# A change to a kernel

A Trainium2 kernel in raw Bass. Each change is traced through the code before it is run; then its result is given, and at the end why.

## The inputs

From the reference program:

~~~python
kernel_name = 'mk_conv_attn_hybrid_d4_conv_nchw128_9806b4'
~~~

The reference program's inputs, by name, type and shape:

~~~text
x: float32 [4, 128, 64, 64]
L0_conv_w_value: float32 [128, 128]
L0_conv_b_value: float32 [128]
L0_conv_w_off: float32 [128, 256]
L0_conv_b_off: float32 [256]
L0_conv_w_out: float32 [128, 128]
L0_conv_b_out: float32 [128]
L0_conv_bn_gamma: float32 [128]
L0_conv_bn_beta: float32 [128]
L0_conv_bn_mean: float32 [128]
L0_conv_bn_var: float32 [128]
L1_conv_lin1_w: float32 [128, 128]
L1_conv_lin1_b: float32 [128]
L1_conv_dw_w: float32 [128, 1, 3, 3]
L1_conv_dw_b: float32 [128]
L1_conv_fc_in_w: float32 [128, 32]
L1_conv_mam_in_w: float32 [2, 32, 257]
L1_conv_mam_conv_w: float32 [2, 192, 4]
L1_conv_mam_conv_b: float32 [2, 192]
L1_conv_mam_dt_bias: float32 [2, 1]
L1_conv_mam_A_log: float32 [2, 1]
L1_conv_mam_D: float32 [2, 1]
L1_conv_mam_norm_w: float32 [2, 64]
L1_conv_mam_out_w: float32 [2, 64, 32]
L1_conv_fc_out_w: float32 [32, 128]
L1_conv_bn_g: float32 [128]
L1_conv_bn_b: float32 [128]
L1_conv_conv4_w: float32 [128, 128]
L1_conv_conv4_b: float32 [128]
L2_attn_theta_attn: float32 [8]
L2_attn_phi_ffn: float32 [8]
L2_attn_w1: float32 [2048, 8]
L2_attn_b1: float32 [2048]
L2_attn_w2: float32 [128, 2048]
L2_attn_b2: float32 [128]
L2_attn_gamma1: float32 [128]
L2_attn_beta1: float32 [128]
L2_attn_gamma2: float32 [128]
L2_attn_beta2: float32 [128]
L2_ffn_router_w: float32 [128, 8]
L2_ffn_router_b: float32 [8]
L2_ffn_expert_w: float32 [8, 128, 128]
L2_ffn_expert_b: float32 [8, 128]
L3_attn_W1: float32 [256, 16]
L3_attn_b1: float32 [16]
L3_attn_w2: float32 [16, 1]
L3_attn_b2: float32 [1]
L3_ffn_router_w: float32 [128, 8]
L3_ffn_router_b: float32 [8]
L3_ffn_expert_w: float32 [8, 128, 128]
L3_ffn_expert_b: float32 [8, 128]
~~~

## The kernel

This version passes the check below. Parts that the changes do not touch are left out, as marked.

~~~python
from contextlib import ExitStack, contextmanager
import numpy as np
import concourse.bass as bass
from concourse import mybir
F32 = mybir.dt.float32
BF16 = mybir.dt.bfloat16
I32 = mybir.dt.int32
U32 = mybir.dt.uint32
ACT = mybir.ActivationFunctionType
ALU = mybir.AluOpType
AX = mybir.AxisListType
P = 128
NB, HH, WW = 4, 64, 64
L = HH * WW
NT = L // P
BANK = 512
NEG = -1.0e30
G, K, OM = 8, 9, 32
# ... lines 19 to 25 left out
    before = p[:, None] <= p[None, :]
# ... lines 27 to 50 left out
    def sem(name, start=1):
        used.append(nc.alloc_semaphore(tag + name))
        if start:
            nc.gpsimd.sem_inc(used[-1], start)
        return used[-1]
# ... lines 56 to 59 left out
    def __init__(self, eng, sem, base=0):
        self.eng, self.sem, self.base, self.n = eng, sem, base, 0
# ... lines 62 to 106 left out
def deform_near(nc, d, X, C, far_flag):
    tag = "near_"
    with stage_semaphores(nc, tag) as sem, ExitStack() as ctx:
        def sb(name, shape, dt=F32):
            return ctx.enter_context(nc.sbuf_tensor(tag + name, shape, dt))
# ... lines 112 to 117 left out
        D, at = {}, 0
# ... lines 119 to 652 left out
        def _(t):
# ... lines 654 to 719 left out
            def spread_shift(U, k):
# ... lines 721 to 725 left out
                for s in range(2):
                    for h in range(2):
                        o = 64 * ((h + s) % 2)
                        last = t.matmul(wp[o:o + 64, r, s, :], e[64 * h:64 * h + 36, :], PP[64 * h:64 * h + 36, n % PR_, s * BANK:(s + 1) * BANK],
                                        start=True, stop=True, tile_position=(64 * h, o))
# ... lines 731 to 781 left out
def deform_wide(nc, d, X, consts):
# ... lines 783 to 785 left out
    UT = NT // 2
    UN = UT * P
    GK = G * K
    with stage_semaphores(nc, tag) as sem, ExitStack() as ctx:
        def sb(name, shape, dt=F32):
            return ctx.enter_context(nc.sbuf_tensor(tag + name, shape, dt))
        VP = sb("values_padded", [P, 3 * L])
        XN = sb("x_normed", [P, L])
        OMT = sb("offsets_masks", [P, NT * G * OM])
# ... lines 795 to 802 left out
        W = sb("shift_weights", [P, UT * G])
# ... lines 804 to 822 left out
        C, at = dict(consts), 0
# ... lines 824 to 933 left out
        def _(a):
# ... lines 935 to 937 left out
            with a.Fori(0, NB) as b:
# ... lines 939 to 944 left out
                with a.Fori(0, 2) as u:
                    U = b * 2 + u
                    taps = OMT[:, bass.ds(u * UT * G * OM, UT * G * OM)].rearrange("p (a c) -> p a c", c=OM)
                    with a.Fori(D0, D1) as dy:
                        DD = U * ND + dy - D0
                        a.wait_ge(hx_ready, 1 + DD * ND)
                        a.activation(AY[:, :, :, :].rearrange("p t g k -> p (t g) k"), taps[:, :, 1:2 * K:2], ACT.Abs, bias=C["negd"][:, bass.ds(dy, 1)]).then_inc(ay_ready, 1)
# ... lines 952 to 954 left out
                        def hat(dx, r, behind):
                            S = DD * ND + dx - D0
                            a.wait_ge(hx_ready, 1 + S)
                            a.activation(AXX[:, :, :, :].rearrange("p t g k -> p (t g) k"), taps[:, :, 0:2 * K:2], ACT.Abs, bias=C["negd"][:, bass.ds(dx, 1)]).then_inc(ax_ready, 1)
# ... lines 959 to 991 left out
                for j in range(8):
                    if j >= 4:
                        t.wait_ge(val_stored, 1 + b * 8 + j - 3)
                    t.matmul(wp[:, (j % 4) * BANK:(j % 4 + 1) * BANK], WV[:, :], XN[:, j * BANK:(j + 1) * BANK], start=True, stop=True).then_inc(val_ready, 1)
                t.wait_ge(y_ready, 1 + b * 2)
                for j in range(16):
                    if j >= 4:
                        t.wait_ge(om_stored, 1 + b * 16 + j - 3)
                    for i in range(2):
                        last = t.matmul(acc[:, (j % 4) * BANK + i * G * OM:(j % 4) * BANK + (i + 1) * G * OM], XN[:, (2 * j + i) * P:(2 * j + i + 1) * P], WF[:, :], start=True, stop=True)
                    last.then_inc(offs_ready, 1)
                with t.Fori(0, 2) as u:
                    U = b * 2 + u
                    t.wait_ge(om_stored, 1 + b * 16 + 16)
                    t.wait_ge(val_stored, 1 + b * 8 + 8)
                    t.wait_ge(y_ready, 1 + U)
                    for q in range(4):
                        t.matmul(acc[:, q * BANK:(q + 1) * BANK], ZR[:, 0:P], ZR[:, :], start=True, stop=False)
                    with t.Fori(D0, D1) as dy:
                        DD = U * ND + dy - D0
                        def spread_weights(dx, h):
                            S = DD * ND + dx - D0
                            t.wait_ge(wide_ready, 1 + S * 2 + h + 1)
                            for i in range(h * UT // 2, (h + 1) * UT // 2):
                                last = t.transpose(wp[:, i * P:(i + 1) * P], WW16[:, i * P:(i + 1) * P], C["ident"])
                            last.then_inc(spread, 1)
                        def add_products(dx, h):
                            S = DD * ND + dx - D0
                            for q in range(2 * h, 2 * h + 2):
                                last = t.matmul(acc[:, q * BANK:(q + 1) * BANK], WO[:, :], PR[:, q * BANK:(q + 1) * BANK], start=False, stop=False)
                            last.then_inc(mm_done, 1)
                        t.wait_ge(prod_ready, 1 + DD * ND * 2)
                        for h in range(2):
                            spread_weights(D0, h)
                        with t.Fori(0, (ND - 1) // 2) as pair:
                            dx = D0 + pair * 2
                            for r in range(2):
                                for h in range(2):
                                    t.wait_ge(prod_ready, 1 + (DD * ND + dx + r - D0) * 2 + h + 1)
                                    spread_weights(dx + r + 1, h)
                                    add_products(dx + r, h)
                        for h in range(2):
                            t.wait_ge(prod_ready, 1 + (DD * ND + ND - 1) * 2 + h + 1)
                            add_products(D1 - 1, h)
                    for q in range(4):
                        last = t.matmul(acc[:, q * BANK:(q + 1) * BANK], ZR[:, 0:P], ZR[:, :], start=False, stop=True)
                    last.then_inc(unit_done, 1)
DM, DI, DC = 32, 64, 4
NC = NT
NJ = L // BANK
QC = BANK // P
RPB = BANK // WW
MAMBA = (("lin1", P), ("conv4", P), ("fc_out", P), ("fc_out_T", P), ("w_in_f", 4 * DI), ("w_in_b", 4 * DI), ("fc_in", DM), ("w_out", DM), ("w_dt", 2),
         ("dw", 9), ("lin1_b", 1), ("dw_b", 1), ("bn_g", 1), ("bn_b", 1), ("conv4_b", 1), ("norm_w", 1), ("dt_bias", 2), ("A_log", 2), ("D", 2), ("conv_b", 3))
MAMBA_TAPS = 2 * 3 * DI
def mamba_rows(w):
    rows = {"lin1": w["lin1_w"], "conv4": w["conv4_w"], "fc_out": np.tile(w["fc_out_w"], (NB, 1)), "fc_out_T": np.tile(w["fc_out_w"].T, (1, NB)),
            "fc_in": w["fc_in_w"], "w_out": w["mam_out_w"].reshape(2 * DI, DM), "dw": w["dw_w"].reshape(P, 9),
            "w_dt": np.tile(w["mam_in_w"][:, :, 4 * DI].T, (NB, 1)), "norm_w": w["mam_norm_w"].reshape(P, 1),
            "conv_b": np.concatenate([w["mam_conv_b"][:, k * DI:(k + 1) * DI].reshape(P, 1) for k in range(3)], axis=1)}
    taps = []
    for dr, n in ((0, "w_in_f"), (1, "w_in_b")):
        a = np.tile(w["mam_in_w"][dr][:, DI:4 * DI], (DC, 1))
        z = np.zeros((P, DI), np.float32)
        z[P - DM:] = w["mam_in_w"][dr][:, 0:DI]
        rows[n] = np.concatenate([a, z], axis=1)
        taps.append(np.repeat(w["mam_conv_w"][dr].T, DM, axis=0))
    for n in ("lin1_b", "dw_b", "bn_g", "bn_b", "conv4_b"):
        rows[n] = w[n].reshape(P, 1)
    for n in ("dt_bias", "A_log", "D"):
        rows[n] = np.broadcast_to(w["mam_" + n].reshape(1, 2), (P, 2))
    return np.concatenate([rows[n] for n, _ in MAMBA] + taps, axis=1)
LN_AND_EXP = 6
def mamba_layer(nc, d, X, C):
    tag = "l1_"
    with stage_semaphores(nc, tag) as sem, ExitStack() as ctx:
        def sb(name, shape, dt=F32):
            return ctx.enter_context(nc.sbuf_tensor(tag + name, shape, dt))
        WP, PAD, OR = WW + 2, DC - 1, HH // 2 + 2
        O1 = sb("lin1_rows", [P, OR * WP])
# ... lines 1072 to 1078 stand in the diff
        HS, HC = sb("states", [P, NC + 2, DI]), sb("state_sum_carried", [P, DI])
        R = sb("decay_steps", [P, 2, QC, P])
        E = sb("decay", [P, 2, BANK])
        CE, YZ, SQ = (sb(n, [P, BANK]) for n in ("C_decayed", "y_gated", "squares"))
        n_w = sum(n for _, n in MAMBA)
        WALL = sb("weights", [P, n_w])
        W, at = {}, 0
        for n, wide in MAMBA:
            W[n] = WALL[:, at:at + wide]
            at += wide
        TAPS = R[:, :, :, :].rearrange("p r c t -> p (r c t)")[:, 0:MAMBA_TAPS]
        M2, DG = sb("gate_weights", [P, P]), sb("D_diag", [P, 2, P])
        ONES, MEAN64 = sb("ones", [P, P]), sb("mean_64", [P, P])
        NEA = sb("minus_exp_A", [P, 2])
        DX, DE = sb("dt_raw", [P, 2, NC]), sb("dt_exp", [P, 2, NC])
        DT, AV, NCS, EL = (sb(n, [P, 2, 2, NC]) for n in ("dt", "decay_log", "minus_decay_sum", "decay_to_end"))
        ECH = sb("chunk_decay", [P, 2, NC])
        ST = sb("stats", [P, NB * NJ, 6])
        MV, SC, SH, GB = sb("bn_mean_var", [P, 2]), sb("bn_scale", [P, 1]), sb("bn_shift", [P, 1]), sb("gate_bias", [P, 1])
        ps = ctx.enter_context(nc.psum_tensor(tag + "sums", [P, 8, BANK], F32))
        CUM, YB, HB = 4, 6, 7
        DTS = ps[:, HB, QC * DI:QC * DI + 2 * NC]
        (loaded, cleared, nea_exp, wprep) = (sem(n) for n in ("loaded", "cleared", "exp_A", "weights_ready"))
        (lin_done, o1_ready, o1_edge, tap_sum, dw_ready, o2_ready, fc_done, s_ready) = (
# ... lines 1103 to 1110 stand in the diff
            sem(n) for n in ("steps_ready", "log_decay", "masked", "decay_in_ready", "decay_ready", "C_decayed", "CB_done", "CB_decayed", "y_done", "y_gated",
                             "squares_ready", "mean_square", "rms_log", "rms_ready", "y_normed", "projected", "scan_stored", "o_done", "stats_ready"))
        (bn_step, bn_var, bn_std, sc_ready, m2_done, m2_ready, gate_done, gate_ready, x_step) = (
            sem(n) for n in ("bn_step", "bn_var", "bn_std", "bn_ready", "gate_weights_done", "gate_weights_ready", "gate_sums", "gate_ready", "x_done"))
        block = ctx.enter_context(nc.Block())
        NBLK = NB * NJ
        A2, P2, TAIL = 9, 17, 18
        STEPS = NBLK + TAIL
        def falling(b):
            return b % 2 == 1
        def block_in(m):
            b, k = divmod(m, NJ)
            return b, (NJ - 1 - k if falling(b) else k)
        def block_out(q):
            b, k = divmod(q, NJ)
            return b, (k if falling(b) else NJ - 1 - k)
        def valid(n):
            return 0 <= n < NBLK
        def turn_of(q):
            b, k = divmod(q, NJ)
            return b * NJ + NJ - 1 - k
        def dt_image(g):
            return g // NJ - 1 if g % NJ == 0 and 1 <= g // NJ <= NB else None
        uses = [("lin", 0, 0), ("lin", 1, 1)]
        turn = 2
        for g in range(STEPS):
            q, m, n = g - P2, g - A2, g - 1
            of_step = [("B", m), ("C", m), ("fc", n), ("out", q - 1), ("lin", g + 2), ("x", m), ("z", m), ("tB", m), ("rms", q), ("bn", q - 1), ("tx", m)]
            if dt_image(g) is not None:
                of_step.append(("ct", dt_image(g)))
            for kind, i in of_step:
                if not valid(i):
                    continue
                if kind in ("rms", "out"):
                    uses.append((kind, i, 3))
                else:
                    turn = (turn + 1) % (4 if g < P2 else 3)
                    uses.append((kind, i, turn))
        BANK_OF = {(kind, i): at for kind, i, at in uses}
        BEFORE = {}
        for x, (kind, i, at) in enumerate(uses):
            same = [y for y in uses[:x] if y[2] == at]
            if same:
                BEFORE[kind, i] = same[-1][0:2]
        EMPTIED = {"lin": o1_ready, "fc": s_ready, "B": b_ready, "C": c_ready, "x": x_ready, "z": z_ready, "tB": bd_ready, "tx": xt_ready,
                   "rms": yn_ready, "out": s2_ready, "bn": st_ready, "ct": ech_ready}
        def bank(kind, i):
            return ps[:, BANK_OF[kind, i], :]
        def cols(a, b, r, c):
            return a[:, b % 2, r, c:c + 1]
        @block.sync
        def _(sp):
            sp.dma_start(WALL[:, :], d["mamba"][:, 0:n_w]).then_inc(loaded, 16)
            sp.dma_start(TAPS, d["mamba"][:, n_w:n_w + MAMBA_TAPS]).then_inc(loaded, 16)
            sp.wait_ge(cleared, 1 + 4)
# ... lines 1166 to 1178 stand in the diff
            pool.memset(S2[:, 0:PAD], 0.0).then_inc(cleared, 1)
            pool.memset(S2[:, PAD + L:], 0.0).then_inc(cleared, 1)
            pool.memset(ONES[:, :], 1.0).then_inc(cleared, 1)
            pool.memset(MEAN64[:, :], 0.0).then_inc(cleared, 1)
            pool.wait_ge(cleared, 1 + 5)
            for r in range(2):
                pool.memset(MEAN64[DI * r:DI * r + DI, DI * r:DI * r + DI], 1.0 / DI).then_inc(cleared, 1)
            pool.wait_ge(wprep, 1 + 1)
            for q in range(NBLK):
                b, j = block_out(q)
                pool.wait_ge(dt_ready, 1 + 2 * b + 2)
                if q:
                    pool.wait_ge(cum_done, 1 + q)
                for r in range(2):
                    pool.tensor_tensor(R[:, r, :, :], C["tri_" + "fb"[r]].unsqueeze(1).to_broadcast([P, QC, P]),
                                       AV[:, b % 2, r, QC * j:QC * j + QC].unsqueeze(2).to_broadcast([P, QC, P]), ALU.mult).then_inc(r_ready, 1)
        @block.vector
        def _(v):
            taps = Chain(v, tap_sum)
            states = Chain(v, h_step)
            def state_sums(m):
                b, j = block_in(m)
                r = 1 if falling(b) else 0
                h, o = slice(DI * r, DI * r + DI), slice(DI - DI * r, P - DI * r)
                chunks = [QC * j + (QC - 1 - i if r else i) for i in range(QC)]
                step = -1 if r else 1
                v.wait_ge(hp_done, 1 + m + 1)
                if m % NJ == 0:
                    states(v.memset(HS[h, 1 + chunks[0], :], 0.0))
                else:
                    before = chunks[0] - step
                    states(v.scalar_tensor_tensor(HS[h, 1 + chunks[0], :], HS[h, 1 + before, :], ECH[h, b % 2, before:before + 1], HC[h, :], ALU.mult, ALU.add))
                for c0, c1 in zip(chunks, chunks[1:]):
                    at = ps[h, HB, (c0 % QC) * DI:(c0 % QC + 1) * DI]
                    states(v.scalar_tensor_tensor(HS[h, 1 + c1, :], HS[h, 1 + c0, :], ECH[h, b % 2, c0:c0 + 1], at, ALU.mult, ALU.add))
                c = chunks[-1]
                if m % NJ == NJ - 1:
                    states(v.memset(HS[o, 1 + c, :], 0.0))
                else:
                    states(v.tensor_copy(HC[h, :], ps[h, HB, (c % QC) * DI:(c % QC + 1) * DI]))
                first = 1 + QC * j + (-1 if r == 0 else 1)
                v.tensor_copy(HS[o, first:first + QC, :].rearrange("p c k -> p (c k)"), ps[o, HB, 0:QC * DI]).then_inc(h_ready, 1)
            def states_back(q):
                b, j = block_out(q)
                r = 0 if falling(b) else 1
                h = slice(DI * r, DI * r + DI)
                step = -1 if r else 1
                chunks = [QC * j + (QC - 1 - i if r else i) for i in range(QC)]
                if q % NJ == 0:
                    v.wait_ge(h_ready, 1 + q + NJ)
                    pairs = list(zip(chunks, chunks[1:]))
                else:
                    pairs = list(zip([chunks[0] - step] + chunks, chunks))
                for c0, c1 in pairs:
                    states(v.scalar_tensor_tensor(HS[h, 1 + c1, :], HS[h, 1 + c0, :], ECH[h, b % 2, c0:c0 + 1], HS[h, 1 + c1, :], ALU.mult, ALU.add))
                v.sem_inc(back_ready, 1)
            def decays(q):
                b, j = block_out(q)
                v.wait_ge(cum_done, 1 + q + 1)
                if q:
                    v.wait_ge(y_done, 1 + q)
                for r in range(2):
                    for c in range(QC):
                        last = v.scalar_tensor_tensor(E[:, r, c * P:(c + 1) * P], ps[:, CUM + r, c * P:(c + 1) * P], cols(NCS, b, r, QC * j + c),
                                                      C["neg_" + "fb"[r]], ALU.add, ALU.add)
                    last.then_inc(tm_ready, 1)
            def conv_taps(n, first, end):
                j = n % NJ
                s = RPB * (j % 4)
                if first == 0:
                    v.wait_ge(o1_ready, 1 + min(n + 2, n - j + NJ))
                    if n >= 2:
                        v.wait_ge(fc_done, 1 + n - 1)
                    if n:
                        v.wait_ge(o1_edge, 1 + (n + 3) // NJ)
                dst = O2[:, n % 2, :].rearrange("p (h w) -> p h w", w=WW)
                for k in range(first, end):
                    src = O1v[:, s + k // 3:s + k // 3 + RPB, k % 3:k % 3 + WW]
                    if k == 0:
                        taps(v.tensor_scalar(dst, src, W["dw"][:, 0:1], W["dw_b"], ALU.mult, ALU.add))
                    elif k < 8:
                        taps(v.scalar_tensor_tensor(dst, src, W["dw"][:, k:k + 1], dst, ALU.mult, ALU.add))
# ... lines 1261 to 1268 left out
            for r, n in ((0, "w_in_f"), (1, "w_in_b")):
                v.tensor_tensor(W[n][:, 0:3 * DI], W[n][:, 0:3 * DI], TAPS[:, 3 * DI * r:3 * DI * r + 3 * DI], ALU.mult)
# ... lines 1271 to 1275 left out
            for g in range(STEPS):
# ... lines 1277 to 1321 left out
                if valid(m):
# ... lines 1323 to 1327 left out
                    v.wait_ge(tb_done, 1 + m + 1)
                    if m:
                        v.wait_ge(hp_done, 1 + m)
                    v.tensor_tensor(BD[:, :, :].rearrange("p c (r k) -> p c r k", r=2), bank("tB", m).rearrange("p (c r k) -> p c r k", c=QC, r=2),
                                    EL[:, b % 2, :, QC * j:QC * j + QC].rearrange("p r c -> p c r").unsqueeze(3).to_broadcast([P, QC, 2, DI]),
                                    ALU.mult).then_inc(bd_ready, 1)
# ... lines 1334 to 1343 left out
            v.wait_ge(st_ready, 1 + NBLK)
# ... lines 1345 to 1360 left out
        def _(a):
# ... lines 1362 to 1379 left out
            for g in range(STEPS):
                q, m, n = g - P2, g - A2, g - 1
                b = dt_image(g - 1)
                if b is not None:
                    a.wait_ge(ncs_ready, 1 + 2 * b + 2)
                    a.activation(EL[:, b % 2, :, :], EL[:, b % 2, :, :], ACT.Exp)
                    for r in range(2):
                        h = slice(DI * r, DI * r + DI)
                        ins = a.activation(ECH[h, b % 2, :], bank("ct", b)[h, (2 + r) * NC:(3 + r) * NC], ACT.Exp)
                    ins.then_inc(ech_ready, 1)
                if valid(n):
                    a.wait_ge(dw_ready, 1 + n + 1)
                    a.activation(O2[:, n % 2, :], O2[:, n % 2, :], ACT.Silu).then_inc(o2_ready, 1)
                if valid(m):
                    b, j = block_in(m)
                    if valid(q):
                        a.wait_ge(g_done, 1 + q + 1)
                        a.wait_ge(ce_ready, 1 + q + 1)
                    for k, (dst, done, ready, kind) in ((1, (BT, b_done, b_ready, "B")), (2, (CT, c_done, c_ready, "C"))):
                        a.wait_ge(done, 1 + m + 1)
                        a.activation(dst[:, j * BANK:(j + 1) * BANK], bank(kind, m), ACT.Silu, bias=W["conv_b"][:, k:k + 1]).then_inc(ready, 1)
                if valid(n):
                    b, j = divmod(n, NJ)
                    a.wait_ge(fc_done, 1 + n + 1)
                    a.activation(S2[DM * b:DM * b + DM, PAD + j * BANK:PAD + (j + 1) * BANK], bank("fc", n)[DM * b:DM * b + DM, :], ACT.Copy).then_inc(s_ready, 1)
                if valid(q - 1):
                    b, j = block_out(q - 1)
                    a.wait_ge(out_done, 1 + q)
                    a.activation(S2[DM * b:DM * b + DM, PAD + j * BANK:PAD + (j + 1) * BANK], bank("out", q - 1)[DM * b:DM * b + DM, :], ACT.Copy).then_inc(s2_ready, 1)
                if valid(g + 2):
                    lin1_rows(g + 2)
                if valid(q):
                    a.wait_ge(yz_ready, 1 + q + 1)
                    if q:
                        a.wait_ge(out_done, 1 + q)
                    a.activation(SQ[:, :], YZ[:, :], ACT.Square).then_inc(sq_ready, 1)
                if valid(m):
                    b, j = block_in(m)
                    a.wait_ge(x_done_, 1 + m + 1)
                    if m:
                        a.wait_ge(tx_done, 1 + m)
                    a.activation(XS[:, :], bank("x", m), ACT.Silu, bias=W["conv_b"][:, 0:1]).then_inc(x_ready, 1)
                    a.wait_ge(z_done, 1 + m + 1)
                    a.activation(ZS[:, j * BANK:(j + 1) * BANK], bank("z", m), ACT.Silu).then_inc(z_ready, 1)
                b = dt_image(g)
                if b is not None or valid(q) or valid(q + 1):
                    a.add_instruction(mybir.InstLoadActFuncSet(name=nc.get_next_instruction_name(), ins=[], outs=[], act_func_set_id=LN_AND_EXP))
                if b is not None:
                    a.wait_ge(dx_ready, 1 + b + 1)
                    a.activation(DE[:, :, :], DX[:, :, :], ACT.Abs).then_inc(de_ready, 1)
                    a.wait_ge(de_ready, 1 + 3 * b + 1)
                    a.activation(DE[:, :, :], DE[:, :, :], ACT.Exp, scale=-1.0).then_inc(de_ready, 1)
                    a.wait_ge(de_ready, 1 + 3 * b + 2)
                    a.activation(DE[:, :, :], DE[:, :, :], ACT.Ln, bias=1.0).then_inc(de_ready, 1)
                if valid(q + 1):
                    a.wait_ge(tm_ready, 1 + 2 * (q + 1) + 2)
                    if q + 1:
                        a.wait_ge(y_done, 1 + q + 1)
                    a.activation(CE[0:DI, :], ps[0:DI, CUM, :], ACT.Exp).then_inc(ecs_ready, 1)
                    a.activation(CE[DI:P, :], ps[DI:P, CUM + 1, :], ACT.Exp).then_inc(ecs_ready, 1)
                    a.activation(E[:, :, :], E[:, :, :], ACT.Exp).then_inc(e_ready, 1)
                if valid(m):
                    b, j = block_in(m)
                    a.wait_ge(tx_done, 1 + m + 1)
                    if valid(q):
                        a.wait_ge(y_done, 1 + q + 1)
                    a.activation(XT[:, QC * j:QC * j + QC, :].rearrange("p c k -> p (c k)"), bank("tx", m), ACT.Copy).then_inc(xt_ready, 1)
                if valid(q):
                    ms = bank("rms", q)
                    a.wait_ge(rms_done, 1 + q + 1)
                    a.activation(ms, ms, ACT.Ln, bias=C["eps5"]).then_inc(ln_ready, 1)
                    a.wait_ge(ln_ready, 1 + q + 1)
                    a.activation(ms, ms, ACT.Exp, scale=-0.5).then_inc(rs_ready, 1)
            a.wait_ge(bn_var, 1 + 1)
            a.activation(SC[:, :], SC[:, :], ACT.Sqrt).then_inc(bn_std, 1)
            a.wait_ge(m2_ready, 1 + 1)
            for j in range(NJ):
                s = 4 * (j % 2)
                a.wait_ge(gate_done, 1 + j + 1)
                a.activation(ps[:, s:s + 4, :], ps[:, s:s + 4, :], ACT.Sigmoid, bias=GB[:, 0:1]).then_inc(gate_ready, 1)
        @block.tensor
        def _(t):
            def front(kind, i):
                if (kind, i) in BEFORE:
                    kind_before, k = BEFORE[kind, i]
                    t.wait_ge(EMPTIED[kind_before], 1 + k + 1)
                return bank(kind, i)
            def lin1(n):
                t.matmul(front("lin", n), W["lin1"], X[:, n * BANK:(n + 1) * BANK], start=True, stop=True).then_inc(lin_done, 1)
            def project(m, kind, k, done):
# ... lines 1470 to 1476 stand in the diff
            lin1(0)
            lin1(1)
            t.wait_ge(wprep, 1 + 1)
            t.wait_ge(cleared, 1 + 7)
            for g in range(STEPS):
                q, m, n = g - P2, g - A2, g - 1
                if valid(q):
                    b, j = block_out(q)
                    t.wait_ge(tm_ready, 1 + 2 * q + 2)
                    t.wait_ge(ecs_ready, 1 + 2 * q + 2)
                    t.wait_ge(c_ready, 1 + turn_of(q) + 1)
                    for c in range(QC):
                        for r in range(2):
                            h, at = slice(DI * r, DI * r + DI), slice(j * BANK + c * P, j * BANK + (c + 1) * P)
                            last = t.matmul(ps[:, CUM + r, c * P:(c + 1) * P], BT[h, at], CT[h, at], start=True, stop=True, tile_position=(DI * r, 0))
                    last.then_inc(g_done, 1)
                if valid(m - 1):
                    b, j = block_in(m - 1)
                    t.wait_ge(bd_ready, 1 + m)
                    t.wait_ge(xt_ready, 1 + m)
                    if dt_image(g - 1) is not None:
                        t.wait_ge(dx_ready, 1 + dt_image(g - 1) + 1)
                    if m - 1:
                        t.wait_ge(h_ready, 1 + m - 1)
                    for c in range(QC):
                        for r in range(2):
                            h = slice(DI * r, DI * r + DI)
# ... lines 1504 to 1510 stand in the diff
                    b = n // NJ
                    t.wait_ge(o2_ready, 1 + n + 1)
                    t.matmul(front("fc", n)[DM * b:DM * b + DM, :], W["fc_in"], O2[:, n % 2, :], start=True, stop=True, tile_position=(0, DM * b)).then_inc(fc_done, 1)
                if valid(q - 1):
                    b = (q - 1) // NJ
                    t.wait_ge(yn_ready, 1 + q)
                    t.matmul(front("out", q - 1)[DM * b:DM * b + DM, :], W["w_out"], SQ[:, :], start=True, stop=True, tile_position=(0, DM * b)).then_inc(out_done, 1)
                if valid(g + 2):
                    lin1(g + 2)
                if valid(q):
                    b, j = block_out(q)
                    t.wait_ge(gl_ready, 1 + 2 * q + 2)
                    t.wait_ge(ce_ready, 1 + q + 1)
                    t.wait_ge(xt_ready, 1 + turn_of(q) + 1)
                    t.wait_ge(back_ready, 1 + q + 1)
                    if q:
                        t.wait_ge(yz_ready, 1 + q)
                    for c in range(QC):
                        for s, e in ((0, DG), (1, E)):
                            for r in range(2):
                                h = slice(DI * r, DI * r + DI)
                                rhs = DG[:, r, :] if s == 0 else E[:, r, c * P:(c + 1) * P]
                                t.matmul(ps[h, YB, c * P:(c + 1) * P], XT[:, QC * j + c, h], rhs, start=s == 0 and c == 0, stop=False, tile_position=(0, DI * r))
                    for c in range(QC):
                        for r in range(2):
                            h = slice(DI * r, DI * r + DI)
                            last = t.matmul(ps[h, YB, c * P:(c + 1) * P], HS[h, 1 + QC * j + c, :], CE[h, c * P:(c + 1) * P], start=False, stop=c == QC - 1,
                                            tile_position=(DI * r, DI * r))
                    last.then_inc(y_done, 1)
                if valid(q + 1):
                    t.wait_ge(r_ready, 1 + 2 * (q + 1) + 2)
                    if q + 1:
                        t.wait_ge(gl_ready, 1 + 2 * (q + 1))
                    for r in range(2):
                        last = t.matmul(ps[:, CUM + r, :], ONES[:, :], R[:, r, :, :].rearrange("p c t -> p (c t)"), start=True, stop=True)
                    last.then_inc(cum_done, 1)
                if valid(n):
                    b, j = divmod(n, NJ)
                    h = slice(DM * b, DM * b + DM)
                    t.wait_ge(s_ready, 1 + n + 1)
                    if valid(m - 1):
                        t.wait_ge(h_ready, 1 + m)
                    if j == 0 and b:
                        t.wait_ge(dx_ready, 1 + b)
                    for c in range(QC * j, QC * j + QC):
                        last = t.matmul(DTS[:, 2 * c:2 * c + 2], S2[h, PAD + c * P:PAD + (c + 1) * P], W["w_dt"][h, :], start=True, stop=True, tile_position=(DM * b, 0))
                    if j == NJ - 1:
                        last.then_inc(dtp_done, 1)
                if valid(m):
                    project(m, "x", 0, x_done_)
                    project(m, "z", 3, z_done)
                    j = block_in(m)[1]
                    t.wait_ge(b_ready, 1 + m + 1)
                    at = front("tB", m)
                    for c in range(QC):
                        last = t.transpose(at[:, c * P:(c + 1) * P], BT[:, j * BANK + c * P:j * BANK + (c + 1) * P], C["ident"])
                    last.then_inc(tb_done, 1)
                if valid(q):
                    t.wait_ge(sq_ready, 1 + q + 1)
                    t.matmul(front("rms", q), MEAN64[:, :], SQ[:, :], start=True, stop=True).then_inc(rms_done, 1)
                if valid(q - 1):
                    b, j = block_out(q - 1)
                    h = slice(DM * b, DM * b + DM)
                    t.wait_ge(s2_ready, 1 + q)
                    t.matmul(front("bn", q - 1), W["fc_out"][h, :], S2[h, PAD + j * BANK:PAD + (j + 1) * BANK], start=True, stop=True, tile_position=(DM * b, 0)).then_inc(bn_done, 1)
                if valid(m):
                    t.wait_ge(x_ready, 1 + m + 1)
                    at = front("tx", m)
                    for c in range(QC):
                        last = t.transpose(at[:, c * P:(c + 1) * P], XS[:, c * P:(c + 1) * P], C["ident"])
                    last.then_inc(tx_done, 1)
                b = dt_image(g)
                if b is not None:
                    t.wait_ge(dt_ready, 1 + 2 * b + 2)
                    at = front("ct", b)
                    for r in range(2):
                        t.matmul(at[:, r * NC:(r + 1) * NC], C["tri_" + "fb"[r]], AV[:, b % 2, r, :], start=True, stop=True)
                    t.matmul(at[:, 2 * NC:4 * NC], ONES[:, :], AV[:, b % 2, :, :].rearrange("p r c -> p (r c)"), start=True, stop=True).then_inc(ct_done, 1)
            t.wait_ge(sc_ready, 1 + 1)
            t.matmul(ps[:, 4, 0:P], W["fc_out_T"], DG[:, 0, :], start=True, stop=True)
            t.matmul(ps[:, 4, P:P + 1], W["conv4"], SH[:, :], start=True, stop=True).then_inc(m2_done, 1)
            t.wait_ge(m2_ready, 1 + 1)
            for j in range(NJ):
                if j >= 2:
                    t.wait_ge(x_step, 1 + j - 1)
                for b in range(NB):
                    h = slice(DM * b, DM * b + DM)
                    last = t.matmul(ps[:, 4 * (j % 2) + b, :], M2[h, :], S2[h, PAD + j * BANK:PAD + (j + 1) * BANK], start=True, stop=True, tile_position=(DM * b, 0))
# ... lines 1599 to 1644 left out
def quantum_layer(nc, d, T, C, N):
    nf, NU, NQ, SET = 2048 // P, TT // 4, 4, 4
    with stage_semaphores(nc, "qa_") as sem, ExitStack() as ctx:
        def sb(name, shape, dt=F32):
            return ctx.enter_context(nc.sbuf_tensor("qa_" + name, shape, dt))
        V = sb("x1", [P, TT * P])
        W = sb("weights_in", [P, QW])
# ... lines 1652 to 1674 left out
        qt_turned, qt_ready, h_ready, ha, hv, fo_ready, fs_ready, ft_ready, vsum, v2_ready = (sem(n) for n in (
# ... lines 1676 to 1750 left out
        def _(a):
# ... lines 1752 to 1770 left out
            for t in TURNS:
# ... lines 1772 to 1774 left out
                for q in range(NQ):
# ... lines 1776 to 1778 left out
                    if exists(t):
                        for g in by_scalar(q):
                            a.wait_ge(h_ready, 1 + (t * NQ + q) * SET + g + 1)
# ... lines 1782 to 1801 left out
        def _(t_):
# ... lines 1803 to 1809 left out
            def hidden(n, q):
# ... lines 1811 to 1817 left out
                for g in range(SET):
                    t_.matmul(hp[:, g, :], W1T[32 * g:32 * g + 9, q, :], QT[32 * g:32 * g + 9, n % 2, :], start=True, stop=True, tile_position=(32 * g, 0)).then_inc(h_ready, 1)
# ... lines 1820 to 1861 left out
        def _(v):
# ... lines 1863 to 1917 left out
            for t in TURNS:
                for q in range(NQ):
                    if exists(t):
                        for g in range(SET):
                            if g not in by_scalar(q):
                                v.wait_ge(h_ready, 1 + (t * NQ + q) * SET + g + 1)
# ... lines 1924 to 1967 left out
EX = 8
BIG = 1.0e30
CHUNK_TILES = 16
def moe_layer(nc, d, T, C, N, tag, first, NTL, kept, out=None):
    with stage_semaphores(nc, tag) as sem, ExitStack() as ctx:
        def sb(name, shape, dt=F32):
            return ctx.enter_context(nc.sbuf_tensor(tag + name, shape, dt))
        CK = min(CHUNK_TILES, NTL)
# ... lines 1976 to 1978 left out
        UT = sb("normed_T", [P, 2, CG, BANK])
# ... lines 1980 to 1986 left out
        LG, S1, S2 = (sb(n, [P, CK * EX]) for n in ("logits", "first", "second"))
# ... lines 1988 to 1990 left out
        lg3, s13, s23 = (z[:, :].rearrange("p (t e) -> p t e", e=EX) for z in (LG, S1, S2))
# ... lines 1992 to 2265 left out
GE = 4 * EX
# ... lines 2267 to 2278 left out
def attention_and_experts(nc, d, T, C, N, first_kept, last_kept, out):
    tag = "aa_"
    with stage_semaphores(nc, tag) as sem, ExitStack() as ctx:
        def sb(name, shape, dt=F32):
            return ctx.enter_context(nc.sbuf_tensor(tag + name, shape, dt))
        W = sb("weights_in", [P, AW])
        WG = W[:, 0:64].rearrange("p (j c) -> p j c", c=32)
        WF, B1C, W2C, B2C = W[:, 64:64 + P], W[:, 64 + P:65 + P], W[:, 65 + P:66 + P], W[:, 66 + P:67 + P]
        UN, UT, FR = sb("normed", [P, L]), sb("normed_T", [P, CHUNK]), sb("f_8_times", [P, 2, CHUNK])
# ... lines 2288 to 2298 left out
        LG, S1, S2 = (C["tri_f"][:, k * GE:(k + 1) * GE] for k in range(3))
        M1, M2, F1 = (sb(n, [P, 4]) for n in ("max1", "max2", "pick"))
        GT_ = C["tri_b"][:, 0:2 * GE].rearrange("p (a c) -> p a c", a=2)
        lg3, s13, s23 = (z[:, :].rearrange("p (t e) -> p t e", e=EX) for z in (LG, S1, S2))
# ... lines 2303 to 2509 left out
        def _(t):
# ... lines 2511 to 2523 left out
            def keys(m):
                t.wait_ge(*bank_before("g", m))
                for j in (0, 2, 4, 6, 1, 3, 5, 7):
                    r = j // 2 * 32
                    last = t.matmul(bank("g", m)[r:r + 32, 0:P], WG[:, j % 2, :], UT[:, j:CHUNK:8], start=j % 2 == 0, stop=j % 2 == 1, tile_position=(0, r))
                last.then_inc(full("g", m)[0], 1)
            def scores(n, tt):
# ... lines 2531 to 2538 left out
                for a, b in zip(cuts, cuts[1:]):
                    for q in range(4):
                        s, e = max(a, key_row(n, q, tt)), min(w, b)
                        o = at[q] - key_row(n, q, tt)
                        if s < e:
                            last = t.matmul(sp_[32 * q:32 * q + 32, n % 2, s:e], W2S[:, tt, :], TH[:, p, o + s:o + e], start=tt == 0 and (b == CHUNK or not diagonal), stop=tt == 3, tile_position=(0, 32 * q))
# ... lines 2545 to 2838 left out
def build(nc, d, out, offsets):
    with ExitStack() as ctx:
# ... lines 2841 to 2843 left out
        C = {n: CT[:, o:o + w] for n, (o, w) in offsets.items()}
# ... lines 2845 to 2864 left out
    offsets, at = {}, 0
# ... lines 2866 to 2884 left out
~~~

## The check

Each version is built for the chip and then run in the instruction-level simulator with its race detector on. The run must end, and the outputs must be finite and agree with the reference within bounds. A version can fail by a data race, a semaphore race, a deadlock, NaN or inf, wrong values, a read of memory that it has not written, or a refusal by the build. The simulator fills memory that was never written with NaN and refuses most reads of bytes that still belong to an earlier tile.

## Change 1, to the kernel above

~~~diff
--- before.py
+++ after.py
@@ -1072,7 +1072,7 @@
         O1v = O1[:, :].rearrange("p (h w) -> p h w", w=WP)
         O2 = sb("conv_silu", [P, 2, BANK])
         S2 = sb("scan_in_out", [P, L + 2 * PAD])
-        S4 = sb("taps", [P, 2, BANK])
+        S4 = sb("taps", [P, 2, 2, BANK])
         BT, CT, ZS = (sb(n, [P, L]) for n in ("B_T", "C_T", "z_silu"))
         XT, XS = sb("x_tokens", [P, NC, P]), sb("x_T", [P, BANK])
         BD = sb("B_decayed", [P, QC, P])
@@ -1103,8 +1103,9 @@
             sem(n) for n in ("lin1_done", "lin1_stored", "edge_cleared", "tap_sum", "conv_ready", "conv_silu_ready", "fc_in_done", "s_ready"))
         (dtp_done, dx_ready, de_ready, dt_ready, ct_done, ncs_ready, el_exp, ech_ready, el_ready) = (
             sem(n) for n in ("dt_projected", "dt_biased", "dt_log", "dt_ready", "decay_sums", "minus_sums_ready", "to_end_exp", "chunk_decay_ready", "to_end_ready"))
-        (s4_loaded, b_done, c_done, x_done_, z_done, b_ready, c_ready, x_ready, z_ready, tb_done, bd_ready, tx_done, xt_ready, hp_done, h_step, h_ready, back_ready) = (
-            sem(n) for n in ("taps_loaded", "B_projected", "C_projected", "x_projected", "z_projected", "B_ready", "C_ready", "x_ready", "z_ready", "B_turned",
+        taps_loaded = [sem(n) for n in ("even_taps_loaded", "odd_taps_loaded")]
+        (b_done, c_done, x_done_, z_done, b_ready, c_ready, x_ready, z_ready, tb_done, bd_ready, tx_done, xt_ready, hp_done, h_step, h_ready, back_ready) = (
+            sem(n) for n in ("B_projected", "C_projected", "x_projected", "z_projected", "B_ready", "C_ready", "x_ready", "z_ready", "B_turned",
                              "B_decayed", "x_turned", "x_stored", "state_sums", "state_step", "states_ready", "states_back_ready"))
         (r_ready, cum_done, tm_ready, ecs_ready, e_ready, ce_ready, g_done, gl_ready, y_done, yz_ready, sq_ready, rms_done, ln_ready, rs_ready, yn_ready, out_done,
          s2_ready, bn_done, st_ready) = (
@@ -1166,13 +1167,14 @@
             for m in range(NBLK):
                 b, j = block_in(m)
                 sp.wait_ge(s_ready, 1 + (b + 1) * NJ)
-                if m:
-                    sp.wait_ge(z_done, 1 + m)
+                if m >= 2:
+                    sp.wait_ge(z_done, 1 + m - 1)
                 for r in range(2):
                     for k in range(DC):
                         o = j * BANK + (k if r == 0 else 2 * PAD - k)
-                        sp.dma_start(S4[DM * k:DM * k + DM, r, :], S2[DM * b:DM * b + DM, o:o + BANK]).then_inc(s4_loaded, 16)
-            sp.wait_ge(s4_loaded, 1 + NBLK * 2 * DC * 16)
+                        sp.dma_start(S4[DM * k:DM * k + DM, m % 2, r, :], S2[DM * b:DM * b + DM, o:o + BANK]).then_inc(taps_loaded[m % 2], 16)
+            for loaded_of in taps_loaded:
+                sp.wait_ge(loaded_of, 1 + NBLK // 2 * 2 * DC * 16)
         @block.gpsimd
         def _(pool):
             pool.memset(O1[:, :], 0.0).then_inc(cleared, 1)
@@ -1470,7 +1472,7 @@
                 at = front(kind, m)
                 for r, n in ((0, "w_in_f"), (1, "w_in_b")):
                     h = slice(DI * r, DI * r + DI)
-                    last = t.matmul(at[h, :], W[n][:, DI * k:DI * k + DI], S4[:, r, :], start=True, stop=True, tile_position=(0, DI * r))
+                    last = t.matmul(at[h, :], W[n][:, DI * k:DI * k + DI], S4[:, m % 2, r, :], start=True, stop=True, tile_position=(0, DI * r))
                 last.then_inc(done, 1)
             t.wait_ge(loaded, 1 + 2 * 16)
             t.wait_ge(cleared, 1 + 1)
@@ -1504,7 +1506,7 @@
                             last = t.matmul(ps[h, HB, c * DI:(c + 1) * DI], BD[:, c, h], XT[:, QC * j + c, h], start=True, stop=True, tile_position=(0, DI * r))
                     last.then_inc(hp_done, 1)
                 if valid(m):
-                    t.wait_ge(s4_loaded, 1 + (m + 1) * 2 * DC * 16)
+                    t.wait_ge(taps_loaded[m % 2], 1 + (m // 2 + 1) * 2 * DC * 16)
                     project(m, "B", 1, b_done)
                     project(m, "C", 2, c_done)
                 if valid(n):
~~~

### Trace

**Step 1. The hunks in order.**
- Allocation: `S4` grows from `[P, 2, BANK]` to `[P, 2, 2, BANK]`, with the new second axis as a slot.
- Semaphores: `s4_loaded` goes. `taps_loaded` becomes a list of two, and the long tuple loses one target and one name.
- Sync queue: the wait on `z_done` becomes `if m >= 2` with value `1 + m - 1`. The DMA destination takes `m % 2`, the increment goes to `taps_loaded[m % 2]`, and the closing wait becomes two.
- `project`: the moving operand becomes `S4[:, m % 2, r, :]`.
- Tensor loop: the wait becomes `taps_loaded[m % 2]` at `1 + (m // 2 + 1) * 2 * DC * 16`.

**Step 2. Names and counts.** The left side now holds b_done, c_done, x_done_, z_done (4), b_ready, c_ready, x_ready, z_ready (8), tb_done, bd_ready, tx_done, xt_ready (12), hp_done, h_step, h_ready, back_ready (16). The strings are four "projected", four "ready", "B_turned" (9), then "B_decayed" to "states_back_ready" (7), 16 in all. The unpacking matches, and every name keeps its string. Both printed users of `s4_loaded` are replaced. This stage allocates 4+8+9+17+19+9 = 66 semaphores before and 67 after.

**Step 3. Does the larger S4 fit?** `S4` goes from 2·512·4 = 4096 to 8192 bytes per partition. The stage's bytes are:
- O1 34·66·4 = 8976, O2 4096, S2 4102·4 = 16408, S4 8192: 37672.
- BT, CT, ZS 49152: 86824. XT 16384, XS 2048, BD 2048: 107304.
- HS 34·64·4 = 8704, HC 256: 116264. R 4096, E 4096, CE/YZ/SQ 6144: 130600.
- WALL: 512 + 512 + 64 + 2 + 9 + 6 + 6 + 3 = 1114 columns, 4456: 135056.
- M2 512, DG 1024, ONES 512, MEAN64 512, NEA 8: 137624. DX, DE 512: 138136. DT, AV, NCS, EL 2048: 140184. ECH 256, ST 768, small ones 20: 141228.

`X` is indexed up to 32·512 columns; if fp32, that is 65536, giving 206764. The Trainium skill's SBUF page puts usable space at about 208 KiB, so about 6,000 bytes remain for the constants. Five 128-wide constants are named in the printed lines (ident, tri_f, tri_b, neg_f, neg_b), 2560 bytes, for 209324 and about 3,500 bytes to spare before the narrow ones. The allocation lines in `build` are left out, so this sum is not complete. On the printed lines it fits, and padding of the few odd-sized tensors costs a couple of hundred bytes.

**Step 4. The DMAs and slots, first trips.** For m=0, b=0, j=0: the sync queue waits `s_ready` ≥ 9, meaning all eight fc copies of image 0. Eight DMAs write `S4[32k:32k+32, 0, r, :]`, each 32 partitions by 512 contiguous elements, and each adds 16 to the even semaphore: 1 → 129. For m=1 there is no z_done wait; eight DMAs write slot 1 and take the odd semaphore to 129. Tensor for m=0 waits even ≥ 1 + 1·128 = 129, and for m=1 odd ≥ 129.

Can completions of block 1 fill the count for block 0? The DMA page warns of exactly this when in-flight transfers share one semaphore. Here they increment different semaphores, and each wait asks for the full count of its eight DMAs, so partial arrival meets neither.

**Step 5. Reuse of a slot.** For m=2 the sync queue waits `z_done` ≥ 1 + 2 - 1 = 2. `project(m', "z", 3, z_done)` takes z_done to 2 + m', so 2 means project 0's z. Is z the last reader of the slot? For one m the order is B, C, then x, z in the same trip; all four read `S4[:, m % 2, ...]`, and nothing printed reads S4 later. The increment is on z's final matmul, and the TensorE page says matmuls complete in program order, so all four projections of block 0 have finished.

Middle trip m=17: the wait is z_done ≥ 17 = 2 + 15, block 15, the previous odd block. Last trip m=31: the wait is 31 = 2 + 29, block 29. The index is not off by one.

Does that also order DMA m+2 after DMA m, for writes and for the shared semaphore? Tensor passed `taps_loaded[m % 2]` at its full value before issuing B of m, and z of m follows. Thus at most one block per semaphore is in flight; the count for m+2 starts from a settled value. For m=31 the tensor wait is 1 + 16·128 = 2049, and 1 + 16·128 also closes the sync queue: 32 // 2 · 128 + 1 = 2049 on each parity.

**Step 6. Does loading earlier read S2 too early, or too late?** Loads now run up to two blocks ahead. Block m=8 (b=1) still waits s_ready ≥ 17, so every input row of image 1 is in S2, including the 3-column overlap with neighbouring blocks. The pads lie under `sp.wait_ge(cleared, 1 + 4)`, covering both S2 pad memsets.

The other hazard is the scan output, which the scalar engine writes back over S2's rows of image b. The first such write, q=8b, comes in step g = 8b+18 after `out_done`. In that step tensor has already handled m = 8b+9, and before that waited for taps of all blocks up to 8b+7, image b's last. The two parities are both waited on by tensor, so the removal of a single running count loses no ordering. For b=3, blocks past 31 are invalid, but block 31's wait was passed at g=40, before g=42.

**Step 7. Could anything now wait for ever?** Block 0's load needs fc n=7, issued by tensor at g=8 and copied by the scalar engine in that same step; project 0 is at g=9. Block 8 needs n=15 at g=16, project 8 at g=17. The z_done wait is looser than before, one block further back, and z of m-2 precedes B of m on tensor. No cycle appears.

**Step 8. Operand legality.** `S4[:, m % 2, r, :]` is [128, 512] unit-step fp32, a full moving operand from SBUF. Partitions come from dim 0 alone on both the DMA and matmul sides. `m` inside `project` is its parameter, and calls pass block_in's own m, so reader and writer agree on the slot.

**Step 9. Weighing.** The riskiest new access is the DMA of block m+2 into slot m % 2 while block m+1 is being projected. It is closed by `sp.wait_ge(z_done, 1 + m - 1)` together with tensor's per-parity full-count wait. The one residue is SBUF space, which the printed sizes leave fitting with a few KiB. No fault was found, so the forecast is that the version passes.

Verdict before the run: it passes the check (chance of passing: 92 in 100).

### Result

The version passed the check.

## Why change 1 passed

A near version failed with a semaphore race:

~~~text
SemaphoreRace: PE (I-12919) waits for semaphore $121 l1_taps_loaded >= 129, which can be met by SP (I-8770) (incremented it to 17), SP (I-8771) (incremented it to 33), SP (I-8772) (incremented it to 49), SP (I-8773) (incremented it to 65), SP (I-8774) (incremented it to 81), SP (I-8775) (incremented it to 97), SP (I-8776) (incremented it to 113), SP (I-8777) (incremented it to 129) and also by SP (I-8774) (incremented it to 81), SP (I-8775) (incremented it to 97), SP (I-8776) (incremented it to 113), SP (I-8777) (incremented it to 129), SP (I-8779) (incremented it to 145), SP (I-8780) (incremented it to 161), SP (I-8781) (incremented it to 177), SP (I-8782) (incremented it to 193): on hardwa [cut]
~~~

From that version to this one:

~~~diff
--- before.py
+++ after.py
@@ -1104,6 +1104,7 @@
         (dtp_done, dx_ready, de_ready, dt_ready, ct_done, ncs_ready, el_exp, ech_ready, el_ready) = (
             sem(n) for n in ("dt_projected", "dt_biased", "dt_log", "dt_ready", "decay_sums", "minus_sums_ready", "to_end_exp", "chunk_decay_ready", "to_end_ready"))
-        (s4_loaded, b_done, c_done, x_done_, z_done, b_ready, c_ready, x_ready, z_ready, tb_done, bd_ready, tx_done, xt_ready, hp_done, h_step, h_ready, back_ready) = (
-            sem(n) for n in ("taps_loaded", "B_projected", "C_projected", "x_projected", "z_projected", "B_ready", "C_ready", "x_ready", "z_ready", "B_turned",
+        taps_loaded = [sem(n) for n in ("even_taps_loaded", "odd_taps_loaded")]
+        (b_done, c_done, x_done_, z_done, b_ready, c_ready, x_ready, z_ready, tb_done, bd_ready, tx_done, xt_ready, hp_done, h_step, h_ready, back_ready) = (
+            sem(n) for n in ("B_projected", "C_projected", "x_projected", "z_projected", "B_ready", "C_ready", "x_ready", "z_ready", "B_turned",
                              "B_decayed", "x_turned", "x_stored", "state_sums", "state_step", "states_ready", "states_back_ready"))
         (r_ready, cum_done, tm_ready, ecs_ready, e_ready, ce_ready, g_done, gl_ready, y_done, yz_ready, sq_ready, rms_done, ln_ready, rs_ready, yn_ready, out_done,
@@ -1172,6 +1173,7 @@
                     for k in range(DC):
                         o = j * BANK + (k if r == 0 else 2 * PAD - k)
-                        sp.dma_start(S4[DM * k:DM * k + DM, m % 2, r, :], S2[DM * b:DM * b + DM, o:o + BANK]).then_inc(s4_loaded, 16)
-            sp.wait_ge(s4_loaded, 1 + NBLK * 2 * DC * 16)
+                        sp.dma_start(S4[DM * k:DM * k + DM, m % 2, r, :], S2[DM * b:DM * b + DM, o:o + BANK]).then_inc(taps_loaded[m % 2], 16)
+            for loaded_of in taps_loaded:
+                sp.wait_ge(loaded_of, 1 + NBLK // 2 * 2 * DC * 16)
         @block.gpsimd
         def _(pool):
@@ -1505,5 +1507,5 @@
                     last.then_inc(hp_done, 1)
                 if valid(m):
-                    t.wait_ge(s4_loaded, 1 + (m + 1) * 2 * DC * 16)
+                    t.wait_ge(taps_loaded[m % 2], 1 + (m // 2 + 1) * 2 * DC * 16)
                     project(m, "B", 1, b_done)
                     project(m, "C", 2, c_done)
~~~

The change doubles `S4` and relaxes the sync queue's wait to `if m >= 2`, so block 1's eight DMAs can be in flight with block 0's. Tensor's wait before `project(0, "B", ...)` must mean that block 0's eight loads have landed.

`taps_loaded[m % 2]` keeps it so. Block 0 raises the even semaphore from 1 to 129 and block 1 the odd one. Block 2 reuses the even one only after `sp.wait_ge(z_done, 1 + m - 1)`, and tensor issues that z only after its own full-count wait.

The near version counts every block on one `s4_loaded`. Its message names PE waiting for `l1_taps_loaded >= 129`, met by I-8770 to I-8777, or by I-8774 to I-8777 with I-8779 to I-8782. Either set is eight increments of 16. The second leaves out four loads of the first set and takes four that SP issued later, likely block 1's. Matmuls could then read `S4` rows not yet landed.

The rule comes from the message and from the Trainium skill's DMA page: two DMAs in flight on one semaphore can fill each other's count, so each in-flight slot needs its own where a wait asks for one slot's count and not for the total of all in flight.

On a chip. No chip run of this version is shown, and a pass in the simulator leaves that open.

The trace in hindsight. Step 4 decided it: separate semaphores per parity, each awaited at all eight completions. Step 5 completes it, with at most one block outstanding per semaphore; its recounted waits 2, 17, 31 and 2049 hold.

Step 2 is false in "Both printed users of `s4_loaded` are replaced": there are three, namely the DMA's `then_inc`, the sync queue's closing wait and tensor's wait. All three are replaced.

Step 3's sum recounts to 141228 bytes, but its total rests on left-out lines, with `X` taken as fp32 and the constants incomplete. The pass settles that the allocation fits. It also settles step 7's doubt about an endless wait.

To carry over. When a load buffer gains a second slot and its producer may run a block ahead, check that each slot has its own DMA semaphore, or that a block's loads are issued only after the earlier block's have landed, and that reuse of a slot waits for the last reader, which itself waited for the full count.
